# A change to a kernel

A Trainium2 kernel in raw Bass. Each change is traced through the code before it is run; then its result is given, and at the end why.

## The inputs

From the reference program:

~~~python
kernel_name = 'mk_xattn_ffn_d1_seqx_r4_38bf6c'
~~~

The reference program's inputs, by name, type and shape:

~~~text
x: float32 [4, 1024, 256]
ctx_1024: float32 [4, 154, 256]
L0_xattn_Wq: float32 [256, 256]
L0_xattn_Wk: float32 [256, 256]
L0_xattn_Wv: float32 [256, 256]
L0_xattn_Wp: float32 [256, 256]
L0_xattn_bp: float32 [256]
L0_xattn_ln_g: float32 [16]
L0_xattn_ln_b: float32 [16]
L0_ffn_W_gate_router: float32 [256, 8]
L0_ffn_expert_bias: float32 [8]
L0_ffn_Wg: float32 [8, 256, 192]
L0_ffn_Wu: float32 [8, 256, 192]
L0_ffn_Wd: float32 [8, 192, 256]
L0_ffn_Wg_s: float32 [256, 192]
L0_ffn_Wu_s: float32 [256, 192]
L0_ffn_Wd_s: float32 [192, 256]
~~~

## The kernel

This version passes the check below. Parts that the changes do not touch are left out, as marked.

~~~python
from contextlib import ExitStack
import concourse.bass as bass
from concourse import mybir
from concourse.bass import ds
import numpy as np
F32 = mybir.dt.float32
F16 = mybir.dt.float16
I32 = mybir.dt.int32
ALU = mybir.AluOpType
ACT = mybir.ActivationFunctionType
AX = mybir.AxisListType.X
P = 128
B, N, D = 4, 1024, 256
M, H, HD = 154, 16, 16
KC = D // P
GH = 4
G = H // GH
GW = GH * HD
KT = B + 1
# ... lines 20 to 28 left out
TILES = B * N // P
E, F = 8, 192
FC = 2
FP = F // FC
SLOTS = 2 * TILES + E
# ... lines 34 to 38 left out
SPARE = (SLOTS - 2 * TILES) * P
QUADS = TILES // 4
PARTS = 4
PT = TILES // PARTS
# ... lines 43 to 47 left out
BASE = 16 * QUADS // 4
def quads(eng, tiles, body):
    body(0)
    with eng.Fori(1, tiles // 4 - 1) as a:
        body(a)
    body(tiles // 4 - 1)
def more(a, tiles):
    return not (isinstance(a, int) and a == tiles // 4 - 1)
def build(nc, x, xT, ctxT, wq, wkv, wp, bp, ln_g, ln_b, centre, ident, ident16, own, wr, wgu, wd, wgu_s, wd_s, e_bias, tri_c, rev_c, reg_c, tok_c, tst_c, fill_c,
          gate_c, x2_cols, sorted_rows, out):
    ctx = ExitStack()
    with ctx:
# ... lines 60 to 63 left out
        def sem(name):
            return ctx.enter_context(nc.semaphore(name))
        def views(memory, *shapes):
            at, out_ = 0, []
            for shape in shapes:
                n_ = int(np.prod(shape))
                v_ = memory[:, at:at + n_]
                if len(shape) == 2:
                    v_ = v_.rearrange("p (a b) -> p a b", a=shape[0])
                if len(shape) == 3:
                    v_ = v_.rearrange("p (a b c) -> p a b c", a=shape[0], b=shape[1])
                out_.append(v_)
                at += n_
            return out_
# ... lines 78 to 80 left out
        wq_sb = sb("wq_sb", [P, KC, D])
        wp_sb = sb("wp_sb", [P, KC, D])
        wr_sb = sb("wr_sb", [P, KC, E])
        bp_sb = sb("bp_sb", [P, D])
        gb = sb("gb", [P, 2, HD])
        hmean = sb("hmean", [P, KC, 2, H])
        wgus_sb = sb("wgus_sb", [P, KC, 2 * F])
        wds_sb = sb("wds_sb", [P, FC, D])
        X1 = sb("X1", [P, TILES, D])
        XR = sb("XR", [P, TILES, ROW])
        LG = sb("LG", [P, TILES, E])
        X2T = sb("X2T", [P, 2, TT * D])
        experts = sb("experts", [P, KC * E * 2 * F + FC * E * D])
        attn = sb("attn", [P, 2 * CH * QH + 3 * G * QH // 2])
        scores_in = sb("scores_in", [P, 2 * G * KT * P // 2 + 2 * B * G * P // 2])
        VS = sb("VS", [P, B, H, 2 * HD])
# ... lines 97 to 102 left out
        x_in = sb("x_in", [P, 2, KC, TT * P])
# ... lines 104 to 108 left out
        route = sb("route", [P, 2 * P + 3 * E + TILES + 9 * PT * E + 8 * PT + 3 * E + 4 * PT + 2 * TILES])
# ... lines 110 to 124 left out
        KT_ = scores_in[:, 0:k_words].bitcast(F16).rearrange("p (l g n) -> p l g n", l=2, g=G)
        KR = scores_in[:, k_words:].bitcast(F16).rearrange("p (l g b n) -> p l g b n", l=2, g=G, b=B)
        scr = experts[:, :]
        khat_f, ktmp_f, kbias_f, khl_f, cen, wq_raw, wkv_sb, kss, kln, kr, gco = views(
            scr, (KT * D,), (KT * D,), (KT * D,), (2 * KT * D,), (KC, D), (KC, D), (KC, 2 * D), (KT * H,), (KT * H,), (KT * H,), (4, HD))
        khat, ktmp, kbias = (a.rearrange("p (r d) -> p r d", d=HD) for a in (khat_f, ktmp_f, kbias_f))
        khl = khl_f.bitcast(F16).rearrange("p (l t h a d) -> p l t h a d", l=2, t=KT, h=H, a=2)
        c_x, = views(XR[:, :, :].rearrange("p t r -> p (t r)"), (KC, (KT + B) * P))
        early_x = [x_in[:, 0], x_in[:, 1], OTT[:, 0, 0:KC * TT * P].rearrange("p (k t) -> p k t", k=KC)]
        wgu_sb, wd_sb = views(experts[:, :], (KC, E, 2 * F), (FC, E, D))
        (tri, ones, ebias, rev, region, tokens, ex, sc, sbias, cand, oh1, oh2, cum_a, cum_b, slot, small, carry, total, base, pos_f, pos, wts) = views(
            route[:, :], (P,), (P,), (E,), (E,), (E,), (TILES,), *[(PT, E)] * 9, (8, PT), (E,), (E,), (E,), (2, PT), (2, TILES), (2, PT))
        pos = pos.bitcast(I32)
        (tstart, gates_at, wide, etf, etile, behind, rowt, sel, w_slot, dest, gate, flags, zero, count, padded, sums, spare, spare_at) = views(
            attn[:, :], (SLOTS,), (2, SLOTS), (SLOTS, E), (SLOTS,), (SLOTS,), (SLOTS,), (SLOTS,), (3, 2), (SLOTS,), (SLOTS,), (2, SLOTS), (2, SLOTS), (ROW,), (2, E), (E,), (2, E), (2, E), (E,))
        etile = etile.bitcast(I32)
        rowt = rowt.bitcast(I32)
# ... lines 142 to 147 stand in the diff
                "p (k q) d -> p k (q d)", k=4))
        bankS = ps("bankS", [P, GH, 512])
        bankV = ps("bankV", [P, 512])
        bankD = ps("bankD", [P, 512])
        bankQ = ps("bankQ", [P, 512])
        bankR = ps("bankR", [P, 512])
        kv_in = sem("kv_in")
        kx_in = sem("kx_in")
        v_in = sem("v_in")
        x_early = [sem(f"x_early{n}") for n in range(EARLY)]
# ... lines 158 to 221 left out
        r_based = sem("r_based")
        spares = sem("spares")
        aside_n = {e_.engine: sem(f"aside{n_}") for n_, e_ in enumerate((nc.sync, nc.scalar, nc.vector, nc.gpsimd))}
        r_in = sem("r_in")
        ws_in = sem("ws_in")
        w_in = sem("w_in")
        lx_st = sem("lx_st")
        r_exp = sem("r_exp")
        r_tot = sem("r_tot")
# ... lines 231 to 237 stand in the diff
        f_xt, f_xc, f_gu, f_si, f_h, f_ht, f_hc, f_y, f_yd = (
            {k: sem(f"{k}_{n_}") for k in kinds_} for n_ in ("xt", "xc", "gu", "si", "h", "ht", "hc", "y", "yd"))
        e_dst = sem("e_dst")
        e_chain = sem("e_chain")
        y_st = [sem(f"y_st{i}") for i in range(4)]
        spare_set = sem("spare_set")
        def gate_bank(k):
            return bankS[:, k % 2, :]
        def down_bank(k):
            return bankS[:, 2 + k % 2, 0:D]
# ... lines 248 to 252 left out
        def aside(eng):
            eng.sem_inc(aside_n[eng.engine], 1)
        squares = lambda n: X2T[:, n, :] if n < 2 else nq[:, :, :, :, :].rearrange("p t g j d -> p (t g j d)")
        q_bank = lambda n: bankR[:, :] if n == 1 else bankQ[:, :]
        halves = [(hl, g) for hl in range(2) for g in range(G)]
        turn_bank = [bankS[:, 3, :], bankV[:, :], bankD[:, :]]
        key_bank = bankS[:, 0:3, :].rearrange("p b n -> p (b n)")[:, 0:KT * D]
        value_bank = [bankS[:, 3, :], bankV[:, :], bankD[:, :]]
# ... lines 261 to 263 left out
        def _(sp):
            for k in range(KC):
                sp.dma_start(wkv_sb[:, k], wkv[k * P:(k + 1) * P]).then_inc(kv_in, 16)
            for dst, src in ((cen, centre), (wq_raw, wq)):
                sp.dma_start(dst, src.rearrange("(k p) n -> p k n", p=P)).then_inc(wq_in, 16)
            for k in range(KC):
                sp.dma_start(c_x[:, k, 0:KT * P], ctxT[k * P:(k + 1) * P, 0:KT * P]).then_inc(kx_in, 16)
            for dst, src in ((gb[:, 0, :], ln_g.partition_broadcast(P)), (gb[:, 1, :], ln_b.partition_broadcast(P)),
                             (own_sb[:], own), (id16[:], ident16)):
                sp.dma_start(dst, src).then_inc(g_in, 16)
            sp.dma_start(X1[:, 0:EARLY * TT, :], x_t[:, 0:EARLY * TT]).then_inc(x_rows[0], 16)
            for k in range(KC):
                sp.dma_start(c_x[:, k, KT * P:], ctxT[k * P:(k + 1) * P, KT * P:]).then_inc(v_in, 16)
            for dst, src in ((bp_sb[:], bp.partition_broadcast(P)), (id32[:], ident), (wp_sb[:], wp.rearrange("(k p) n -> p k n", p=P)),
                             (wr_sb[:], wr.rearrange("(k p) n -> p k n", p=P))):
                sp.dma_start(dst, src).then_inc(c_in, 16)
            for b, (t0, t1) in enumerate(((EARLY * TT, 16), (16, TILES))):
                sp.dma_start(X1[:, t0:t1, :], x_t[:, t0:t1]).then_inc(x_rows[b + 1], 16)
            for dst, src in ((tri, tri_c[0]), (ones, tri_c[1]), (ebias, e_bias.partition_broadcast(P)), (rev, rev_c), (region, reg_c), (carry, reg_c),
# ... lines 283 to 289 stand in the diff
                sp.dma_start(x2_cols[m], X2T[:, m % 2, :]).then_inc(x2t_st[m % 2], 16)
            sp.wait_ge(kr_set, GH)
            sp.wait_ge(v_rows, 4)
            sp.wait_ge(v_rest, 4)
            sp.wait_ge(k_u, 1)
            sp.wait_ge(kt_rd, len(halves))
            for k in range(KC):
                sp.dma_start(wgu_sb[:, k], wgu[k * P:(k + 1) * P]).then_inc(w_in, 16)
            for k in range(FC):
                sp.dma_start(wd_sb[0:FP, k], wd[k * FP:(k + 1) * FP]).then_inc(w_in, 16)
# ... lines 300 to 311 stand in the diff
            sp.wait_ge(pv_ready, UNITS)
            for dst, src in ((tstart, tst_c), (gates_at, gate_c), (zero, fill_c[0])):
                sp.dma_start(dst, src).then_inc(t_in, 16)
            load_shared(1)
            for k, m in enumerate(late):
                sp.wait_ge(l_xs, k + 1)
                sp.dma_start(x2_cols[m], X2T[:, k, :]).then_inc(lx_st, 16)
            for a in range(2, QUADS - 1):
                load_shared(a)
            sp.wait_ge(lx_st, 16 * len(late))
            load_shared(QUADS - 1)
            for i in range(4):
                sp.wait_ge(scat[i], 16 * ((2 * TILES + E) // 4))
            sp.wait_ge(routed, 1)
            sp.wait_ge(nowhere_set, 16)
            def load_rows(a):
                for h in range(2):
                    if not isinstance(a, int) or a >= 1:
                        sp.wait_ge(f_xt["e"], 2 * a + (h - 1))
                        sp.wait_ge(e_dst, 2 * a + (h - 1))
                    aside(sp)
                    for k in (2 * h, 2 * h + 1):
                        at = sp.value_load(rowt[0:1, ds(4 * a + k, 1)], min_val=0, max_val=ROWS // P - 1)
                        sp.dma_start(x_row[:, k], sorted_rows[ds(at, 1), :, :].rearrange("o p r -> p (o r)")).then_inc(f_ld["e"][h], 16)
            quads(sp, SLOTS, load_rows)
            for i in range(4):
                sp.wait_ge(y_st[i], BASE + 4 * SLOTS)
        @block.gpsimd
        def _(pool):
# ... lines 341 to 354 left out
            pool.tensor_tensor(kbias, khat, gco[:, 1, :].unsqueeze(1).to_broadcast([P, KT * H, HD]), ALU.mult).then_inc(k_bp, 1)
# ... lines 356 to 375 left out
            for j in range(GH):
                rows = slice(32 * j, 32 * j + 32)
                if j >= 1:
                    pool.wait_ge(kr_set, j)
                pool.tensor_copy(KR[rows, :, :, :, 32 * j:32 * j + 32].rearrange("p l g b r -> p (l g) b r"),
                                 KT_[rows, :, :, B * P:].rearrange("p l g (b r) -> p (l g) b r", b=B)).then_inc(kr_set, 1)
            def biased(m):
                pool.wait_ge(qv_ready, m + 1)
                pool.tensor_tensor(X1[:, TT * m:TT * m + TT], X1[:, TT * m:TT * m + TT],
                                   bp_sb[:, :].unsqueeze(1).to_broadcast([P, TT, D]), ALU.add).then_inc(bias_done, 1)
            pool.wait_ge(kr_set, GH)
            for b in range(3):
                pool.wait_ge(x_rows[b], 16)
# ... lines 389 to 395 stand in the diff
                pool.indirect_dma_start(sorted_rows.rearrange("s p r -> (s p) r"), bass.IndirectOffsetOnAxis(ap=index, axis=0), rows, None,
                                        bounds_check=ROWS - 1, oob_is_err=False).then_inc(scat[n_scat[0] % 4], 16)
                n_scat[0] += 1
            def scattered(c, j):
                t, k = PT * c + j // 2, j % 2
                scatter(XR[:, t, :], pos[:, k, t:t + 1])
            for m in range(PIECES):
                biased(m)
                n = m + EARLY + 1
# ... lines 405 to 408 left out
                    pool.wait_ge(x2_ready, PP)
                    for j in range(4 * (m - PIECES + 5), 4 * (m - PIECES + 6)):
                        pool.wait_ge(pv_ready, UNITS // 2 + 2 + j // 2)
                        scattered(0, j)
            pool.wait_ge(placed, 2)
            pool.wait_ge(x2_ready, 2 * PP)
            for j in range(2 * PT):
                pool.wait_ge(pv_ready, UNITS - 8 + j // 2)
                scattered(1, j)
# ... lines 418 to 430 stand in the diff
            pool.wait_ge(spares, 1)
            pool.wait_ge(t_in, 16 * 3)
            for e in range(E):
                scatter(zero, spare_at[:, e:e + 1])
            set_out(QUADS - 2)
            set_out(QUADS - 1)
            pool.wait_ge(spare_set, 16)
            for k in range(4):
                pool.wait_ge(y_st[k], BASE)
            pool.wait_ge(routed, 1)
            for i in range(SLOTS):
                pool.wait_ge(f_yd["e"], i + 1)
                if i >= 3:
                    pool.wait_ge(y_st[(i - 3) % 4], BASE + 16 * ((i - 3) // 4 + 1))
                for k in range(min(i, 2)):
                    landed = pool.value_load(gate[0:1, k, i:i + 1], min_val=BASE, max_val=BASE + 4 * SLOTS)
                    pool.wait_ge(y_st[(i - 1 - k) % 4], landed)
                    aside(pool)
                pool.indirect_dma_start(out, bass.IndirectOffsetOnAxis(ap=dest[:, i:i + 1], axis=0), y_out[:, i % 4], None,
                                        bounds_check=B * N + SPARE - 1, oob_is_err=True, compute_op=ALU.add).then_inc(y_st[i % 4], 16)
        @block.scalar
        def _(act):
# ... lines 453 to 479 left out
            def value_rows(b2):
                act.wait_ge(v_rd, b2 + 1)
                act.wait_ge(v_zero, 1)
                src = value_bank[b2 % 3].rearrange("p (b h a d) -> p b h a d", b=2, a=2, d=HD)
                dst = VS[:, 2 * b2:2 * b2 + 2].rearrange("p b (h a) d -> p b h a d", a=2)
                for a_ in range(2):
                    act.activation(dst[:, :, :, a_, a_ * HD:(a_ + 1) * HD], src[:, :, :, a_, :], ACT.Copy).then_inc(v_rows, 1)
# ... lines 487 to 520 left out
            def exps(u, chunks):
# ... lines 522 to 527 left out
                for c in chunks:
                    act.wait_ge(s_ready, 2 * u + (1 if c < GH else 2))
                    act.activation(Pb[:, u % 2, c, :], bankS[:, c % GH, :], ACT.Exp,
# ... lines 531 to 586 left out
            for k, m in enumerate(late):
# ... lines 588 to 590 left out
                act.activation(late_r[:, k], late_r[:, k], ACT.Exp, scale=-0.5).then_inc(l_or, 1)
            def columns(a):
                for h in range(2):
                    act.wait_ge(f_xt["e"], 2 * a + (h + 1))
                    act.activation(x_col[:, 2 * h:2 * h + 2], row_bank(h).rearrange("p (t c) -> p t c", t=2), ACT.Copy) \
                        .then_inc(f_xc["e"], 1)
            def ffn(kind, tiles):
                def gates(a):
                    for k in range(4):
                        act.wait_ge(f_gu[kind], 4 * a + (k + 1))
# ... lines 601 to 610 stand in the diff
                act.wait_ge(x2t_st[k], 16 * (LATE // 2))
                act.activation(X2T[:, k, :], late_bank[k], ACT.Copy).then_inc(l_xs, 1)
            act.wait_ge(o_done, LATE)
            act.wait_ge(l_done, len(late))
            logit_exps(PARTS - 1)
            for a in range(1, QUADS):
                shared(a)
            columns(0)
            quads(act, SLOTS, ffn("e", SLOTS))
        @block.tensor
        def _(pe):
            def times_two(bank, width, columns, weights):
                for t in range(TT):
                    for k in range(KC):
                        last = pe.matmul(bank[:, t * width:(t + 1) * width], columns(t, k), weights[:, k, :], start=(k == 0), stop=(k == KC - 1))
                return last
            def turn_two(bank, rows):
                for t in range(TT):
                    for k in range(KC):
                        last = pe.transpose(bank[:, (t * KC + k) * P:(t * KC + k + 1) * P], rows[:, t, k * P:(k + 1) * P], id32[:, :])
                return last
            def values(b2):
                if b2 >= 3:
                    pe.wait_ge(v_rows, 2)
                for b in range(2):
                    for k in range(KC):
                        at = (2 * b2 + b + (1 if b2 >= 2 else 0)) * P
                        last = pe.matmul(value_bank[b2 % 3][:, b * D:(b + 1) * D], c_x[:, k, at:at + P],
                                         wkv_sb[:, k, D:2 * D], start=(k == 0), stop=(k == KC - 1))
# ... lines 640 to 667 left out
            for mt in range(KC):
                for k in range(KC):
                    last = pe.matmul(bankQ[:, mt * D:(mt + 1) * D], cen[:, k, mt * P:(mt + 1) * P], wq_raw[:, k, :],
                                     start=(k == 0), stop=(k == KC - 1))
# ... lines 672 to 674 left out
            for t in range(KT):
                for k in range(KC):
                    last = pe.matmul(key_bank[:, t * D:(t + 1) * D], c_x[:, k, t * P:(t + 1) * P], wkv_sb[:, k, 0:D],
                                     start=(k == 0), stop=(k == KC - 1))
# ... lines 679 to 684 left out
            pe.wait_ge(v_in, 16 * KC)
# ... lines 686 to 699 left out
            def scores(u):
# ... lines 701 to 711 left out
                for hl in range(2):
                    for j in range(GH):
                        rows = slice(32 * j, 32 * j + 32)
                        last = pe.matmul(bankS[:, j, :], KT_[rows, hl, g, b * P:(b + 1) * P], q[rows, :], start=(hl == 0), stop=(hl == 1))
                last.then_inc(s_ready, 1)
            def rest_scores(u):
# ... lines 718 to 723 left out
                for hl in range(2):
                    last = pe.matmul(bankS[:, 0, :], KR[:, hl, g, b, :], q, start=(hl == 0), stop=(hl == 1))
                last.then_inc(s_ready, 1)
            def weighted(u):
# ... lines 728 to 734 left out
                for a_ in range(2):
                    for c, (v_at, d_at) in enumerate(at):
                        pe.matmul(bankV[v_at:v_at + 32, :], VS[:, b, GH * g + 2 * c + a_, :], Pb[:, u % 2, 2 * c + a_, :], start=(a_ == 0), stop=False)
                    for c, (v_at, d_at) in enumerate(at):
                        pe.matmul(bankD[d_at:d_at + 32, :], ON[:, a_, :], Pb[:, u % 2, 2 * c + a_, :], start=(a_ == 0), stop=False)
                for c, (v_at, d_at) in enumerate(at):
                    pe.matmul(bankV[v_at:v_at + 32, :], VR[:, b, g, 32 * c:32 * c + 32], Pb[:, u % 2, GH, :], start=False, stop=True)
                for c, (v_at, d_at) in enumerate(at):
                    last = pe.matmul(bankD[d_at:d_at + 32, :], ones_r[:, 32 * c:32 * c + 32], Pb[:, u % 2, GH, :], start=False, stop=True)
                last.then_inc(pv_ready, 1)
            def out_project(m, bank):
                n = m // 2
                pe.wait_ge(pv_norm, G * n + G)
                return times_two(bank, D, lambda t, k: OTT[:, (2 * n + k) % 3, 256 * (m % 2) + t * P:256 * (m % 2) + (t + 1) * P], wp_sb)
            def logits(bank, columns):
                return times_two(bank, E, lambda t, k: columns[:, (t * KC + k) * P:(t * KC + k + 1) * P], wr_sb)
# ... lines 751 to 753 left out
            def counts(c, bank):
# ... lines 755 to 757 left out
                pe.matmul(bank[:, TT * E:TT * E + E], tri, total, start=True, stop=True)
                pe.matmul(bank[:, TT * E + E:TT * E + 2 * E], ones, total, start=True, stop=True).then_inc(r_sum, 1)
# ... lines 760 to 794 left out
            for k, m in enumerate(late):
                out_project(m, late_bank[k]).then_inc(l_y, 1)
            def expert(tile):
                return pe.value_load(etile[0:1, ds(tile, 1)], min_val=0, max_val=E - 1)
            def transposes(a, h):
                pe.wait_ge(f_ld["e"][h], 32 * a + 32)
                for t in range(2):
                    for k in range(KC):
                        last = pe.transpose(row_bank(h)[:, (t * KC + k) * P:(t * KC + k + 1) * P], x_row[:, 2 * h + t, k * P:(k + 1) * P], id32[:, :])
                last.then_inc(f_xt["e"], 1)
            def ffn(kind, tiles):
# ... lines 806 to 817 stand in the diff
                        pe.wait_ge(f_h[kind], 4 * a + (k + 1))
                        for c in range(FC):
                            last = pe.transpose((bankQ, bankR)[k % 2][0:FP, c * P:(c + 1) * P], h_in[:, k % 2, c * FP:(c + 1) * FP], id32[:, :])
                        last.then_inc(f_ht[kind], 1)
                    def down(k, e_):
                        pe.wait_ge(f_hc[kind], 4 * a + (k + 1))
# ... lines 824 to 855 stand in the diff
                turn_two(late_bank[k], XR[:, TT * m:TT * m + TT]).then_inc(l_xt, 1)
            for k, m in enumerate(late):
                pe.wait_ge(l_xs, k + 1)
                logits(late_bank[k], X2T[:, k]).then_inc(l_lg, 1)
            shared(1)
            shared(2)
            pe.wait_ge(l_done, len(late))
# ... lines 863 to 868 stand in the diff
            transposes(0, 1)
            quads(pe, SLOTS, ffn("e", SLOTS))
        @block.vector
        def _(dve):
            link_n = [0]
            def link(ins):
                link_n[0] += 1
                ins.then_inc(pre, 1)
                dve.wait_ge(pre, link_n[0])
            each = lambda a, r: a.unsqueeze(1).to_broadcast([P, r, HD])
# ... lines 879 to 881 left out
            link(dve.tensor_scalar(hmean[:, :, 0, :], hmean[:, :, 0, :], 1.0 / HD, None, ALU.mult))
            for k in range(KC):
                last = dve.tensor_tensor(v[:, k], v[:, k], hmean[:, k, 0, :].unsqueeze(2).to_broadcast([P, H, HD]), ALU.subtract)
            last.then_inc(w_h, 1)
            dve.wait_ge(wq_c, 1)
            v = bankQ[:, :].rearrange("p (k h d) -> p k h d", k=KC, d=HD)
            link(dve.tensor_reduce(hmean[:, :, 1, :], v, AX, ALU.add))
            link(dve.tensor_scalar(hmean[:, :, 1, :], hmean[:, :, 1, :], 1.0 / HD, None, ALU.mult))
            for k in range(KC):
                last = dve.tensor_tensor(wq_sb[:, k, :].rearrange("p (h d) -> p h d", d=HD), v[:, k],
                                         hmean[:, k, 1, :].unsqueeze(2).to_broadcast([P, H, HD]), ALU.subtract)
            last.then_inc(w_h, 1)
            dve.wait_ge(g_in, 16 * 4)
            link(dve.tensor_scalar(gco[:, 0:2, :], gb[:, :, :], SCALE, None, ALU.mult))
            link(dve.tensor_tensor(gco[:, 1, :], gco[:, 1, :], gb[:, 0, :], ALU.mult))
            dve.tensor_tensor(gco[:, 0, :], gco[:, 0, :], gb[:, 0, :], ALU.mult)
            link(dve.tensor_tensor(gco[:, 2, :], gb[:, 1, :], gb[:, 1, :], ALU.mult))
            link(dve.tensor_reduce(gco[:, 3, 0:1], gco[:, 2, :], AX, ALU.add))
            dve.tensor_scalar(gco[:, 3, 1:2], gco[:, 3, 0:1], SCALE, None, ALU.mult).then_inc(k_co, 1)
            dve.tensor_copy(OR_[:, :, :], own_sb[:, :].unsqueeze(2).to_broadcast([P, GH, HD]))
            def stats(t0, tiles):
                for t in range(tiles):
                    last = dve.bn_stats(xstat[:, t, :], X1[:, t0 + t, :])
                link(last)
                for t in range(tiles):
                    last = dve.bn_aggr(xmv[:, t, :], xstat[:, t, :])
                link(last)
                link(dve.tensor_scalar(qeps[:, 0:tiles], xmv[:, 0:tiles, 1], EPS, EPS, ALU.add, ALU.mult))
            def spreads(n, at):
# ... lines 911 to 914 left out
                for t in range(TT):
                    last = dve.tensor_scalar(qss[:, n % 2, t * H:(t + 1) * H], qss[:, n % 2, t * H:(t + 1) * H], 1.0 / HD,
                                             qeps[:, at + t:at + t + 1], ALU.mult, ALU.add)
                last.then_inc(qv_ready, 1)
            def queries(n):
# ... lines 920 to 923 left out
                dve.tensor_tensor(nq_h, q_bank(n).rearrange("p (h d) -> p h d", d=HD),
                                  qr[:, n % 2].unsqueeze(2).to_broadcast([P, TT * H, HD]), ALU.mult).then_inc(nq_ready, 1)
# ... lines 926 to 932 left out
            def value_rest(b2):
                dve.wait_ge(v_rd, b2 + 3)
                for b in range(2):
                    dve.tensor_tensor(VR[:, 2 * b2 + b].rearrange("p g (j d) -> p g j d", d=HD),
                                      value_bank[(b2 + 2) % 3][:, b * D:(b + 1) * D].rearrange("p (g j d) -> p g j d", g=G, d=HD),
                                      own_sb[:, :].unsqueeze(1).unsqueeze(3).to_broadcast([P, G, GH, HD]), ALU.mult).then_inc(v_rest, 1)
            dve.wait_ge(k_sq, 1)
            link(dve.tensor_reduce(kss, ktmp, AX, ALU.add))
            dve.tensor_scalar(kss, kss, 1.0 / HD, EPS, ALU.mult, ALU.add).then_inc(k_ss, 1)
# ... lines 942 to 944 left out
            dve.tensor_tensor(khat, key_bank.rearrange("p (r d) -> p r d", d=HD), kr.unsqueeze(2).to_broadcast([P, KT * H, HD]), ALU.mult) \
# ... lines 946 to 948 left out
            link(dve.tensor_tensor(ktmp, khat, each(gco[:, 0, :], KT * H), ALU.mult))
# ... lines 950 to 964 left out
            dve.tensor_scalar(kss, kss, float(HD), 1e-30, ALU.mult, ALU.add).then_inc(gu_in, 1)
# ... lines 966 to 974 left out
            link(dve.tensor_scalar(guard[:, 2:3], guard[:, 1:2], -1.0, GUARD, ALU.mult, ALU.add))
# ... lines 976 to 982 left out
            def norm(u):
# ... lines 984 to 988 left out
                link(dve.tensor_tensor(rec[:, 1], bankD[:, :], rec[:, 0], ALU.mult))
                link(dve.scalar_tensor_tensor(out=rec[:, 1], in0=rec[:, 1], scalar=-2.0, in1=rec[:, 0], op0=ALU.add, op1=ALU.mult))
                for at in (0, GW):
                    dve.scalar_tensor_tensor(out=OTT[at:at + GW, (u // 2) % 3, :], in0=bankV[at:at + GW, :], scalar=-1.0,
                                             in1=rec[GW - at:2 * GW - at, 1], op0=ALU.mult, op1=ALU.mult).then_inc(pv_norm, 1)
            def added(m):
                dve.wait_ge(y_ready, m + 1)
                dve.wait_ge(bias_done, m + 1)
                xr = X1[:, TT * m:TT * m + TT]
                link(dve.tensor_tensor(xr, xr, bankR[:, :].rearrange("p (t d) -> p t d", t=TT), ALU.add))
                for t in range(TT):
                    last = dve.bn_stats(ostat[:, t, :], X1[:, TT * m + t])
# ... lines 1001 to 1005 left out
            def out_rows(m):
# ... lines 1007 to 1009 left out
                for t in range(TT):
                    last = dve.tensor_scalar(XR[:, TT * m + t, 0:D], X1[:, TT * m + t], omv[:, t, 0:1], orr[:, t:t + 1], ALU.subtract, ALU.mult)
# ... lines 1012 to 1015 left out
            tile_of = lambda a: a.unsqueeze(2).to_broadcast([P, PT, E])
            of_e = lambda a: a.unsqueeze(1).to_broadcast([P, PT, E])
# ... lines 1018 to 1024 left out
            def chosen(k):
# ... lines 1026 to 1028 left out
                link(dve.tensor_tensor(cand, cand, of_e(rev), ALU.mult))
                link(dve.tensor_reduce(small[:, 2 + k], cand, AX, ALU.max))
                link(dve.tensor_tensor(oh, cand, tile_of(small[:, 2 + k]), ALU.is_equal))
                link(dve.tensor_tensor(cand, oh, sc, ALU.mult))
                link(dve.tensor_reduce(small[:, 4 + k], cand, AX, ALU.add))
                if k == 0:
                    link(dve.scalar_tensor_tensor(out=sbias, in0=oh, scalar=-BIG, in1=sbias, op0=ALU.mult, op1=ALU.add))
            def counted(c):
# ... lines 1037 to 1050 left out
                link(dve.tensor_tensor(wts, small[:, 4:6], small[:, 7].unsqueeze(1).to_broadcast([P, 2, PT]), ALU.mult))
            def sums_of(c, bank):
                dve.wait_ge(r_sum, c + 1)
                link(dve.tensor_tensor(base, carry, bank[:, TT * E:TT * E + E], ALU.add))
                dve.tensor_tensor(carry, carry, bank[:, TT * E + E:TT * E + 2 * E], ALU.add).then_inc(r_based, 1)
            def places_of(c):
                dve.wait_ge(r_based, c + 1)
                link(dve.tensor_tensor(slot, slot, of_e(base), ALU.add))
                for k, oh in enumerate((oh1, oh2)):
                    link(dve.tensor_tensor(cand, slot, oh, ALU.mult))
# ... lines 1061 to 1064 left out
                dve.tensor_scalar(XR[:, PT * c:PT * c + PT, D + 1], small[:, 2], -1.0, float(E), ALU.mult, ALU.add).then_inc(placed, 1)
# ... lines 1066 to 1103 left out
            def moments(k, m):
                dve.wait_ge(l_y, k + 1)
                dve.wait_ge(bias_done, m + 1)
                xr = X1[:, TT * m:TT * m + TT]
                link(dve.tensor_tensor(xr, xr, late_bank[k].rearrange("p (t d) -> p t d", t=TT), ALU.add))
                for t in range(TT):
                    last = dve.bn_stats(ostat[:, t, :], X1[:, TT * m + t])
# ... lines 1111 to 1115 left out
            def rows_of(k, m):
                dve.wait_ge(l_or, k + 1)
                for t in range(TT):
                    last = dve.tensor_scalar(XR[:, TT * m + t, 0:D], X1[:, TT * m + t], late_mv[:, k, t, 0:1], late_r[:, k, t:t + 1],
                                             ALU.subtract, ALU.mult)
                last.then_inc(l_x2, 1)
            for k, m in enumerate(late):
                moments(k, m)
            for k, m in enumerate(late):
                rows_of(k, m)
            def spare_rows():
# ... lines 1127 to 1132 left out
                link(dve.tensor_tensor(spare[:, 0], carry, tokens[:, 0:1].to_broadcast([P, E]), ALU.add))
                link(dve.tensor_tensor(spare[:, 1], region, padded, ALU.add))
                link(dve.tensor_tensor(spare[:, 1], spare[:, 0], spare[:, 1], ALU.is_ge))
                link(dve.scalar_tensor_tensor(out=spare[:, 0], in0=spare[:, 1], scalar=float(2 * NOROW), in1=spare[:, 0], op0=ALU.mult, op1=ALU.add))
                dve.tensor_copy(spare_at, spare[:, 0]).then_inc(spares, 1)
            def tile_tables():
                a_, b_ = padded, sums[:, 0]
                for n_, step_ in enumerate((1, 2, 4)):
# ... lines 1141 to 1144 left out
                link(dve.tensor_tensor(wide, tstart.unsqueeze(2).to_broadcast([P, SLOTS, E]), ends.unsqueeze(1).to_broadcast([P, SLOTS, E]), ALU.is_ge))
                link(dve.tensor_reduce(etf, wide, AX, ALU.add))
                link(dve.tensor_tensor(wide, wide, padded.unsqueeze(1).to_broadcast([P, SLOTS, E]), ALU.mult))
                link(dve.tensor_reduce(behind, wide, AX, ALU.add))
                link(dve.tensor_tensor(behind, tstart, behind, ALU.subtract))
                for k in range(2):
                    last = dve.tensor_scalar(flags[:, k], behind, float(P * (k + 1)), 16.0, ALU.is_lt, ALU.mult)
                link(last)
                link(dve.tensor_tensor(gate, flags, gates_at, ALU.add))
                link(dve.scalar_tensor_tensor(out=behind, in0=etf, scalar=float(REGION), in1=behind, op0=ALU.mult, op1=ALU.add))
                link(dve.tensor_scalar(behind, behind, 1.0 / P, None, ALU.mult))
# ... lines 1156 to 1158 left out
            def places(a):
                for h in range(2):
                    dve.wait_ge(f_ld["e"][h], 32 * a + 32)
                    aside(dve)
                    of_row = lambda c: x_row[:, 2 * h:2 * h + 2, D + c]
                    dve.tensor_copy(dest[:, ds(4 * a + 2 * h, 2)], of_row(0))
                    dve.tensor_tensor(sel[:, 0], of_row(1), etf[:, ds(4 * a + 2 * h, 2)], ALU.is_equal).then_inc(e_chain, 1)
                    dve.wait_ge(e_chain, 4 * a + (2 * h + 1))
                    dve.tensor_tensor(sel[:, 1], sel[:, 0], of_row(2), ALU.mult)
                    dve.scalar_tensor_tensor(out=sel[:, 2], in0=sel[:, 0], scalar=-1.0, in1=of_row(3), op0=ALU.add, op1=ALU.mult).then_inc(e_chain, 1)
                    dve.wait_ge(e_chain, 4 * a + (2 * h + 2))
                    aside(dve)
                    dve.tensor_tensor(w_slot[:, ds(4 * a + 2 * h, 2)], sel[:, 1], sel[:, 2], ALU.subtract).then_inc(e_dst, 1)
            def ffn(kind, tiles):
                def four(a):
                    def inner(k):
                        dve.wait_ge(f_si[kind], 4 * a + (k + 1))
                        if k >= 2 or not isinstance(a, int) or a >= 1:
                            dve.wait_ge(f_ht[kind], 4 * a + (k - 1))
                        dve.tensor_tensor(h_in[:, k % 2], act_g[:, k], gate_bank(k)[:, F:2 * F], ALU.mult).then_inc(f_h[kind], 1)
                    def columns(k):
                        dve.wait_ge(f_ht[kind], 4 * a + (k + 1))
                        aside(dve)
# ... lines 1182 to 1198 stand in the diff
                    inner(2)
                    columns(1)
                    result(0)
                    inner(3)
                    columns(2)
# ... lines 1204 to 1214 stand in the diff
                dve.tensor_copy(LG[:, TT * m:TT * m + TT, :], late_bank[k][:, 0:TT * E].rearrange("p (t e) -> p t e", e=E)).then_inc(l_done, 1)
            scored(PARTS - 1)
            chosen(0)
            chosen(1)
            shared(1)
            counted(PARTS - 1)
            shared(2)
            sums_of(PARTS - 1, late_bank[0])
            places_of(PARTS - 1)
            spare_rows()
            shared(3)
# ... lines 1226 to 1231 stand in the diff
def kernel(**inputs):
    import concourse.bacc as _bacc
    from concourse.bass_utils import run_bass_kernel_spmd as _run
    g = {k: np.asarray(v) for k, v in inputs.items()}
    a = {}
    a["x"] = g["x"].reshape(B * N, D)
    a["xT"] = np.ascontiguousarray(a["x"].T)
    c = g["ctx_1024"].transpose(2, 0, 1)
    rest = np.zeros((D, B, 32), np.float32)
    rest[:, :, :R_] = c[:, :, P:]
    a["ctxT"] = np.ascontiguousarray(np.concatenate([c[:, :, :P].reshape(D, B * P), rest.reshape(D, P), np.tile(rest, (1, 1, GH)).reshape(D, B * P)], axis=1))
    a["wq"] = np.ascontiguousarray(g["L0_xattn_Wq"].T)
    a["wkv"] = np.ascontiguousarray(np.concatenate([g["L0_xattn_Wk"].T, g["L0_xattn_Wv"].T], axis=1))
    a["wp"] = np.ascontiguousarray(g["L0_xattn_Wp"].T)
    a["bp"] = g["L0_xattn_bp"]
    a["wr"] = g["L0_ffn_W_gate_router"]
    a["ln_g"] = g["L0_xattn_ln_g"]
    a["ln_b"] = g["L0_xattn_ln_b"]
    a["centre"] = (np.eye(D) - 1.0 / D).astype(np.float32)
    a["ident"] = np.eye(P, dtype=np.float32)
    a["ident16"] = np.eye(P, dtype=np.float16)
    part = np.arange(P)[:, None]
    a["own"] = ((part // 32 == np.arange(GH)) & (part % 32 < R_)).astype(np.float32)
# ... lines 1255 to 1262 stand in the diff
    a["rev_c"] = np.tile(np.arange(E, 0, -1, dtype=np.float32), (P, 1))
    a["reg_c"] = np.tile(np.arange(E, dtype=np.float32) * REGION, (P, 1))
    a["tok_c"] = (np.arange(TILES)[None, :] * P + row[:, None]).astype(np.float32)
    a["tst_c"] = np.tile(np.arange(SLOTS, dtype=np.float32) * P, (P, 1))
    a["fill_c"] = np.zeros((SPARE // P, P, ROW), np.float32)
    a["fill_c"][:, :, D] = NOWHERE + np.arange(SPARE).reshape(-1, P)
    i = np.arange(SLOTS)
    a["gate_c"] = np.tile(np.stack([BASE + 16 * ((i - 1) // 4), BASE + 16 * ((i - 2) // 4)]).astype(np.float32), (P, 1, 1))
    nc = _bacc.Bacc("TRN2", target_bir_lowering=False, num_devices=1)
    args = {n: nc.dram_tensor(f"in_{n}", v.shape, mybir.dt.from_np(v.dtype), kind="ExternalInput").ap() for n, v in a.items()}
    out = nc.dram_tensor("out", (B * N + SPARE, D), F32, kind="ExternalOutput").ap()
    scratch = {n: nc.dram_tensor(n, shape, F32, kind="Internal").ap() for n, shape in (
        ("x2_cols", (PIECES, P, TT * D)), ("sorted_rows", (ROWS // P, P, ROW)))}
# ... lines 1276 to 1278 left out
~~~

## The check

Each version is built for the chip and then run in the instruction-level simulator with its race detector on. The run must end, and the outputs must be finite and agree with the reference within bounds. A version can fail by a data race, a semaphore race, a deadlock, NaN or inf, wrong values, a read of memory that it has not written, or a refusal by the build. The simulator fills memory that was never written with NaN and refuses most reads of bytes that still belong to an earlier tile.

## Change 1, to the kernel above

~~~diff
--- before.py
+++ after.py
@@ -142,6 +142,7 @@
         dest = dest.bitcast(I32)
         gate = gate.bitcast(I32)
         spare_at = spare_at.bitcast(I32)
+        xs_col, hs0, hs1, gs0, gs1 = views(scores_in[:, :], (2, 4, D), (2, 4, P), (2, 2, P), (4, P), (4, P))
         x_col, act_g, h_in, h_col = views(scores_in[:, :], (4, D), (4, F), (2, F), (4, D))
         x_row, y_out = views(VS[:, :, :, :].rearrange("p b h d -> p (b h d)"), (4, ROW), (4, D)) if False else (
             views(VS[:, :, :, :].rearrange("p b h d -> p (b h d)"), (4, ROW))[0], VR[:, :, :, :].rearrange("p b g d -> p (b g) d").rearrange(
@@ -231,7 +232,13 @@
         r_sum = sem("r_sum")
         routed = sem("routed")
         scat = [sem(f"scat{i}") for i in range(4)]
-        kinds_ = ("s", "e")
+        kinds_ = ("e",)
+        s_ld = [sem(f"s_ld{h}") for h in range(2)]
+        s_gu = sem("s_gu")
+        s_si = sem("s_si")
+        s_h = sem("s_h")
+        s_y = sem("s_y")
+        s_yd = sem("s_yd")
         l_y, l_ov, l_ln, l_or, l_x2, l_xt, l_xs, l_lg, l_done = (
             sem("l_" + n_) for n_ in ("y", "ov", "ln", "or", "x2", "xt", "xs", "lg", "done"))
         f_ld = {k: [sem(f"{k}_ld{i}") for i in range(2)] for k in kinds_}
@@ -283,7 +290,7 @@
                              (tokens, tok_c)):
                 sp.dma_start(dst, src).then_inc(r_in, 16)
             sp.dma_start(sorted_rows[NOROW // P:], fill_c).then_inc(nowhere_set, 16)
-            for dst, src in ((wgus_sb[:], wgu_s.rearrange("(k p) f -> p k f", p=P)), (wds_sb[0:FP], wd_s.rearrange("(k p) d -> p k d", p=FP))):
+            for dst, src in ((wgus_sb[:], wgu_s.rearrange("(k p) f -> p k f", p=P)), (wds_sb[:], wd_s)):
                 sp.dma_start(dst, src).then_inc(ws_in, 16)
             def store(m):
                 sp.wait_ge(x2t_sb, m + 1)
@@ -300,12 +307,12 @@
             for m in range(LATE):
                 store(m)
             def load_shared(a):
+                if a >= 2:
+                    sp.wait_ge(s_gu, 3 * a - 3)
                 for h in range(2):
-                    if a >= 1:
-                        sp.wait_ge(f_gu["s"], 4 * a + (2 * h - 2))
                     if a < QUADS - 1:
                         sp.wait_ge(x2t_st[h], 16 * (a + 1))
-                    sp.dma_start(x_col[:, 2 * h:2 * h + 2], x2_cols[2 * a + h].rearrange("p (t c) -> p t c", t=2)).then_inc(f_ld["s"][h], 16)
+                    sp.dma_start(xs_col[:, a % 2, 2 * h:2 * h + 2], x2_cols[2 * a + h].rearrange("p (t c) -> p t c", t=2)).then_inc(s_ld[h], 16)
             sp.dma_start(out[B * N:].rearrange("(a p) d -> p a d", p=P), X1[:, 0:SPARE // P, :]).then_inc(spare_set, 16)
             sp.wait_ge(s_ready, 2 * UNITS)
             load_shared(0)
@@ -389,7 +396,7 @@
             pool.wait_ge(c_in, 16 * 4)
             out_t = out[0:B * N].rearrange("(t p) d -> p t d", p=P)
             def set_out(a):
-                pool.wait_ge(f_yd["s"], 4 * a + 4)
+                pool.wait_ge(s_yd, 2 * a + 2)
                 pool.dma_start(out_t[:, 4 * a:4 * a + 4], X1[:, 4 * a:4 * a + 4]).then_inc(y_st[a % 4], 16)
             n_scat = [0]
             def scatter(rows, index):
@@ -418,13 +425,13 @@
             pool.wait_ge(placed, 3)
             pool.wait_ge(x2_ready, 3 * PP)
             for j in range(2 * PT):
-                pool.wait_ge(f_gu["s"], j)
+                pool.wait_ge(s_gu, 3 * j // 4)
                 scattered(2, j)
             pool.wait_ge(placed, 4)
             pool.wait_ge(x2_ready, LATE)
             pool.wait_ge(l_x2, len(late))
             for j in range(2 * PT):
-                pool.wait_ge(f_gu["s"], min(TILES, 16 + j))
+                pool.wait_ge(s_gu, min(3 * QUADS, 12 + 3 * j // 4))
                 scattered(3, j)
                 if j in (0, 1, 2, 4, 8, 12):
                     set_out((0, 1, 2, 4, 8, 12).index(j))
@@ -601,10 +608,18 @@
                         if not isinstance(a, int) or a >= 1:
                             act.wait_ge(f_h[kind], 4 * a + (k - 3))
                         act.activation(act_g[:, k], gate_bank(k)[:, 0:F], ACT.Silu).then_inc(f_si[kind], 1)
-                    if kind == "e" and more(a, tiles):
+                    if more(a, tiles):
                         columns(a + 1)
                 return gates
-            shared = ffn("s", TILES)
+            def shared(a):
+                act.wait_ge(s_gu, 3 * a + 1)
+                if a >= 1:
+                    act.wait_ge(s_h, 2 * a - 1)
+                act.activation(gs0, bankS[:, 0, :], ACT.Silu).then_inc(s_si, 1)
+                act.wait_ge(s_gu, 3 * a + 3)
+                if a >= 1:
+                    act.wait_ge(s_h, 2 * a)
+                act.activation(gs1[0:P // 2], bankS[0:P // 2, 2, :], ACT.Silu).then_inc(s_si, 1)
             shared(0)
             for k, m in enumerate(late):
                 act.wait_ge(l_xt, k + 1)
@@ -806,12 +821,9 @@
                 def four(a):
                     def up(k, e_):
                         if k % 2 == 0:
-                            if kind == "e":
-                                pe.wait_ge(f_xc["e"], 2 * a + (k // 2 + 1))
-                            else:
-                                pe.wait_ge(f_ld["s"][k // 2], 16 * a + 16)
+                            pe.wait_ge(f_xc["e"], 2 * a + (k // 2 + 1))
                         for c in range(KC):
-                            rhs = wgu_sb[:, c, ds(e_, 1), :].rearrange("p o f -> p (o f)") if kind == "e" else wgus_sb[:, c, :]
+                            rhs = wgu_sb[:, c, ds(e_, 1), :].rearrange("p o f -> p (o f)")
                             last = pe.matmul(gate_bank(k)[:, 0:2 * F], x_col[:, k, c * P:(c + 1) * P], rhs, start=(c == 0), stop=(c == KC - 1))
                         last.then_inc(f_gu[kind], 1)
                     def turn(k):
@@ -824,32 +836,61 @@
                         if k >= 2 or not isinstance(a, int) or a >= 1:
                             pe.wait_ge(f_yd[kind], 4 * a + (k - 1))
                         for c in range(FC):
-                            rhs = wd_sb[0:FP, c, ds(e_, 1), :].rearrange("p o d -> p (o d)") if kind == "e" else wds_sb[0:FP, c, :]
+                            rhs = wd_sb[0:FP, c, ds(e_, 1), :].rearrange("p o d -> p (o d)")
                             last = pe.matmul(down_bank(k), h_col[0:FP, k, c * P:(c + 1) * P], rhs,
                                              start=(c == 0), stop=(c == FC - 1))
                         last.then_inc(f_y[kind], 1)
-                    e_ = [None] * 4
-                    if kind == "e":
-                        e_[0] = expert(4 * a)
+                    e_ = [expert(4 * a)] + [None] * 3
                     for k in range(4):
                         up(k, e_[k])
-                        if kind == "e" and k < 3:
+                        if k < 3:
                             e_[k + 1] = expert(4 * a + (k + 1))
                         if k >= 1:
                             turn(k - 1)
                         if k >= 2:
                             down(k - 2, e_[k - 2])
-                    if kind == "e" and more(a, tiles):
+                    if more(a, tiles):
                         transposes(a + 1, 0)
                     turn(3)
                     down(2, e_[2])
-                    if kind == "e" and more(a, tiles):
+                    if more(a, tiles):
                         transposes(a + 1, 1)
                     down(3, e_[3])
                 return four
             pe.wait_ge(ws_in, 16 * 2)
             pe.wait_ge(r_based, 3)
-            shared = ffn("s", TILES)
+            def shared_up(a, c):
+                if c == 0:
+                    for h in range(2):
+                        pe.wait_ge(s_ld[h], 16 * a + 16)
+                if a >= 1:
+                    if c == 0:
+                        pe.wait_ge(s_si, 2 * a - 1)
+                    else:
+                        pe.wait_ge(s_h, 2 * a - 2 + c)
+                for k in range(KC):
+                    last = pe.matmul(bankS[:, c, :], wgus_sb[:, k, c * P:(c + 1) * P], xs_col[:, a % 2, :, k * P:(k + 1) * P],
+                                     start=(k == 0), stop=(k == KC - 1))
+                last.then_inc(s_gu, 1)
+            def shared_down(a):
+                pe.wait_ge(s_h, 2 * a + 2)
+                if a >= 1:
+                    pe.wait_ge(s_yd, 2 * a)
+                banks = (bankS[:, 3, :], bankQ[:, :])
+                half = P // 2
+                for t in range(2):
+                    for r, bank in enumerate(banks):
+                        pe.matmul(bank[:, t * D:(t + 1) * D], hs0[:, a % 2, 2 * r + t], wds_sb[:, 0, :], start=True, stop=False)
+                    for r, bank in enumerate(banks):
+                        rows = slice(half * r, half * r + half)
+                        last = pe.matmul(bank[:, t * D:(t + 1) * D], hs1[rows, a % 2, t], wds_sb[rows, 1, :], start=False, stop=True)
+                last.then_inc(s_y, 1)
+            def shared(a):
+                shared_up(a, 0)
+                shared_up(a, 1)
+                if a >= 1:
+                    shared_down(a - 1)
+                shared_up(a, 2)
             shared(0)
             for k, m in enumerate(late):
                 pe.wait_ge(l_x2, k + 1)
@@ -863,6 +904,7 @@
             counts(3, late_bank[0])
             for a in range(3, QUADS):
                 shared(a)
+            shared_down(QUADS - 1)
             pe.wait_ge(w_in, 16 * (KC + FC))
             pe.wait_ge(routed, 1)
             transposes(0, 0)
@@ -1182,17 +1224,12 @@
                         dve.tensor_copy(h_col[0:FP, k], (bankQ, bankR)[k % 2][0:FP, 0:D]).then_inc(f_hc[kind], 1)
                     def result(k):
                         dve.wait_ge(f_y[kind], 4 * a + (k + 1))
-                        if kind == "s":
-                            aside(dve)
-                            xt = X1[:, ds(4 * a + k, 1), :].rearrange("p o d -> p (o d)")
-                            dve.tensor_tensor(xt, xt, down_bank(k), ALU.add).then_inc(f_yd["s"], 1)
-                        else:
-                            if not isinstance(a, int) or a >= 1:
-                                dve.wait_ge(y_st[k], BASE + 16 * a)
-                            dve.wait_ge(e_dst, 2 * a + (k // 2 + 1))
-                            aside(dve)
-                            w_k = w_slot[:, ds(4 * a + k, 1)]
-                            dve.tensor_tensor(y_out[:, k], down_bank(k), w_k.to_broadcast([P, D]), ALU.mult).then_inc(f_yd["e"], 1)
+                        if not isinstance(a, int) or a >= 1:
+                            dve.wait_ge(y_st[k], BASE + 16 * a)
+                        dve.wait_ge(e_dst, 2 * a + (k // 2 + 1))
+                        aside(dve)
+                        w_k = w_slot[:, ds(4 * a + k, 1)]
+                        dve.tensor_tensor(y_out[:, k], down_bank(k), w_k.to_broadcast([P, D]), ALU.mult).then_inc(f_yd[kind], 1)
                     inner(0)
                     inner(1)
                     columns(0)
@@ -1204,11 +1241,29 @@
                     result(1)
                     columns(3)
                     result(2)
-                    if kind == "e" and more(a, tiles):
+                    if more(a, tiles):
                         places(a + 1)
                     result(3)
                 return four
-            shared = ffn("s", TILES)
+            def shared_result(a):
+                dve.wait_ge(s_y, a + 1)
+                for r, bank in enumerate((bankS[:, 3, :], bankQ[:, :])):
+                    xt = X1[:, 4 * a + 2 * r:4 * a + 2 * r + 2]
+                    dve.tensor_tensor(xt, xt, bank.rearrange("p (t d) -> p t d", t=2), ALU.add).then_inc(s_yd, 1)
+            def shared(a):
+                half = P // 2
+                dve.wait_ge(s_gu, 3 * a + 2)
+                dve.wait_ge(s_si, 2 * a + 1)
+                if a >= 2:
+                    dve.wait_ge(s_y, a - 1)
+                dve.tensor_tensor(hs0[:, a % 2], gs0, bankS[:, 1, :].rearrange("p (t c) -> p t c", t=4), ALU.mult).then_inc(s_h, 1)
+                if a >= 1:
+                    shared_result(a - 1)
+                dve.wait_ge(s_si, 2 * a + 2)
+                for r in range(2):
+                    last = dve.tensor_tensor(hs1[half * r:half * r + half, a % 2], gs1[0:half, 2 * r:2 * r + 2],
+                                             bankS[half:P, 2, 2 * P * r:2 * P * r + 2 * P].rearrange("p (t c) -> p t c", t=2), ALU.mult)
+                last.then_inc(s_h, 1)
             shared(0)
             for k, m in enumerate(late):
                 dve.wait_ge(l_lg, k + 1)
@@ -1226,6 +1281,7 @@
             tile_tables()
             for a in range(4, QUADS):
                 shared(a)
+            shared_result(QUADS - 1)
             places(0)
             quads(dve, SLOTS, ffn("e", SLOTS))
 _OUT = (B, N, D)
@@ -1255,8 +1311,9 @@
     cat = np.concatenate([g["L0_ffn_Wg"], g["L0_ffn_Wu"]], axis=2)
     a["wgu"] = np.ascontiguousarray(cat.transpose(1, 0, 2))
     a["wd"] = np.ascontiguousarray(g["L0_ffn_Wd"].transpose(1, 0, 2))
-    a["wgu_s"] = np.concatenate([g["L0_ffn_Wg_s"], g["L0_ffn_Wu_s"]], axis=1)
-    a["wd_s"] = g["L0_ffn_Wd_s"]
+    gate, up, down = g["L0_ffn_Wg_s"], g["L0_ffn_Wu_s"], g["L0_ffn_Wd_s"]
+    a["wgu_s"] = np.ascontiguousarray(np.concatenate([gate[:, :P], up[:, :P], gate[:, P:], up[:, P:]], axis=1))
+    a["wd_s"] = np.ascontiguousarray(np.stack([down[:P], np.concatenate([down[P:], down[P:]])], axis=1))
     a["e_bias"] = g["L0_ffn_expert_bias"]
     row = np.arange(P)
     a["tri_c"] = np.stack([row[:, None] < row[None, :], np.ones((P, P), bool)]).astype(np.float32)
~~~

### Trace

Step 1. The hunks in order.
- `xs_col, hs0, hs1, gs0, gs1` become new views of `scores_in`, beside the old `x_col, act_g, h_in, h_col`.
- `kinds_` loses `"s"`; new semaphores are `s_ld[0..1]`, `s_gu`, `s_si`, `s_h`, `s_y`, `s_yd`.
- `wds_sb` is loaded whole from a 3-D `wd_s`.
- `load_shared` writes `xs_col[:, a % 2]`. Its wait becomes `s_gu >= 3a-3`, only for `a >= 2`.
- Pool: `set_out` waits on `s_yd`, and the scatter pacing waits on `s_gu`.
- Scalar, PE and DVE: `shared` is rewritten over bankS 0..3 and bankQ; the expert body drops its `kind` branches.
- Host: `wgu_s` columns and `wd_s` rows are reordered.

Step 2. Space. `scores_in` holds 2·4·5·128/2 + 2·4·4·128/2 = 2560 + 2048 = 4608 words. The views take 2048 + 1024 + 512 + 512 + 512 = 4608. They fit exactly, and `views` has a branch for three-dimensional shapes.

Step 3. Do the new views overwrite keys still in use? `KT_` and `KR` lie there. SP passes `sp.wait_ge(s_ready, 2 * UNITS)` before `load_shared(0)`, so every score matmul is over. `gs*` and `hs*` are written after `s_gu`, which PE raises after that. At the other end, `x_col` is written by `columns(0)` after `f_xt["e"] >= 1`, behind `shared_down(QUADS - 1)` on PE; the tensor page has matmuls complete in program order. Both ends are ordered.

Step 4. Data layout. Chunk 0 is gate[:128], chunk 1 is up[:128], and chunk 2 has gate[128:192] on partitions 0..63 and up[128:192] on 64..127. `hs1` half r takes `gs1[0:64, 2r:2r+2]` times `bankS[64:128, 2, 256r:256r+256]`, which is tiles 2r and 2r+1. `wds_sb[:, 1]` carries down[128:192] twice, matching each half. Tile 2r+t lands in bank r, columns t·256, and is added to `X1[4a+2r+t]`. The arithmetic agrees with the reference formula.

Step 5. PSUM groups. In `shared_down`, t=0 of a bank has its `stop` matmul before t=1 issues `start=True` there, so the cleared bits belong to a finished group. The 64-row matmuls with r=0 and r=1 write different banks. DVE's product has one SBUF and one PSUM input.

Step 6. Bank reuse, with a=1. `shared_up(1,0)` waits `s_si >= 1` (bankS 0 read). `shared_up(1,1)` waits `s_h >= 1` (bankS 1 read). `shared_up(1,2)` waits `s_h >= 2` (bankS 2 read). For a=7 these are 13, 13 and 14, the right counts. `shared_down(1)` waits `s_yd >= 2`, both results of quad 0. `hs0[a % 2]` is rewritten at a=2 after `s_y >= 1`, which is down(0). Scalar rewrites `gs0` after `s_h >= 2a-1` and `gs1` after `s_h >= 2a`. All match.

Step 7. Does the pipeline stall? PE runs up(a,0), up(a,1), down(a-1), up(a,2). DVE makes hs0(a) from `s_gu >= 3a+2`, which precedes down(a-1) on PE; then `shared_result(a-1)` gets `s_y >= a`. Totals are `s_gu` 24, `s_h` 16, `s_yd` 16. Pool's largest wait on `s_gu` is 12+11 = 23, and `set_out(7)` asks 16. No cycle appears.

Step 8. `load_shared`, removed waits. The old code, at a=1 and h=0, waited `f_gu["s"] >= 2`, raised by a matmul that had itself waited `f_ld["s"][0] >= 16`. So load 0 had landed before load 1 went out on the same semaphore. What replaces that? Only `if a >= 2: sp.wait_ge(s_gu, 3 * a - 3)`.

Step 9. Buffer reuse under that wait: at a=2, `s_gu >= 3` means all three chunks of quad 0 have read slot 0. At a=7, 18 covers quads 0..5. The bytes of a reused slot are guarded.

Step 10. The count on `s_ld[h]` is a separate question. SP issues `load_shared(0)`, then waits `pv_ready >= UNITS`, issues the table loads, and issues `load_shared(1)`. Nothing there waits for `s_ld` or for anything derived from load 0 landing; `pv_ready` comes from attention. The two DMAs `xs_col[:, 0, 0:2]` and `xs_col[:, 1, 0:2]` can be in flight together, both with `.then_inc(s_ld[0], 16)`. PE waits `pe.wait_ge(s_ld[h], 16 * a + 16)`, which is 16 at a=0.

Step 11. The Trainium skill's page "DMA: Bandwidth & Descriptors" says a DMA's 16 comes from engines finishing separately, and that with two DMAs in flight on one semaphore the later one's increments can fill the earlier one's count. It asks for one semaphore per slot in flight. So 16 may be met by part of load 0 plus part of load 1, with slot 0 incomplete. Being on one SP queue does not help: the same page denies completion order.

Step 12. Does it heal later? Load 2 needs `s_gu >= 3`, only quad 0's work. Load 1 may still be open, since PE asks for `s_ld >= 32` only at `shared_up(1, 0)`. So loads 1 and 2 share the count for the wait of 32. In general loads a and a+1 overlap, since load a+1 waits only for quad a-1's chunks. The fault recurs through every quad.

Step 13. Remaining places. `act.activation(gs0, bankS[:, 0, :], ...)` pairs [P,4,128] with [P,512], and `shared_up` pairs a [P,512] output with a [P,4,128] moving operand. Counts are equal at 512 elements, but the Trainium skill does not say whether the builder compares shapes, so a refusal keeps a small weight. `late_bank` and `row_bank` are left out; whether bankQ is among them cannot be judged here.

Step 14. Weighing. The deciding fault is the shared `s_ld[h]`: a wait of 16 that increments from two unordered DMAs can meet, present in the program order itself. It would also let PE read unlanded bytes, but the ambiguous wait is the cause. A refusal over shapes would come earlier but is much less supported. The forecast is a semaphore race on `s_ld`.

Verdict before the run: it fails with a semaphore race (chance of passing: 12 in 100).

### Result

The version failed with a semaphore race.

~~~text
SemaphoreRace: PE (I-5081) waits for semaphore $192 s_ld0 >= 16, which can be met by SP (I-121) (incremented it to 16) and also by SP (I-129) (incremented it to 32): on hardware the wait may pass after either.
~~~

## Trying a fix

Steps 10 to 12 found this. The message's `s_ld0 >= 16` is PE's wait at a=0; SP's increments to 16 and 32 come from `load_shared(0)` and `load_shared(1)`, h=0. Both `s_ld0` and `s_ld1` need a separate semaphore for each `xs_col` slot.

~~~diff
--- before.py
+++ after.py
@@ -234,5 +234,5 @@
         scat = [sem(f"scat{i}") for i in range(4)]
         kinds_ = ("e",)
-        s_ld = [sem(f"s_ld{h}") for h in range(2)]
+        s_ld = [sem(f"s_ld{n_}") for n_ in range(4)]
         s_gu = sem("s_gu")
         s_si = sem("s_si")
@@ -313,5 +313,5 @@
                     if a < QUADS - 1:
                         sp.wait_ge(x2t_st[h], 16 * (a + 1))
-                    sp.dma_start(xs_col[:, a % 2, 2 * h:2 * h + 2], x2_cols[2 * a + h].rearrange("p (t c) -> p t c", t=2)).then_inc(s_ld[h], 16)
+                    sp.dma_start(xs_col[:, a % 2, 2 * h:2 * h + 2], x2_cols[2 * a + h].rearrange("p (t c) -> p t c", t=2)).then_inc(s_ld[2 * (a % 2) + h], 16)
             sp.dma_start(out[B * N:].rearrange("(a p) d -> p a d", p=P), X1[:, 0:SPARE // P, :]).then_inc(spare_set, 16)
             sp.wait_ge(s_ready, 2 * UNITS)
@@ -863,5 +863,5 @@
                 if c == 0:
                     for h in range(2):
-                        pe.wait_ge(s_ld[h], 16 * a + 16)
+                        pe.wait_ge(s_ld[2 * (a % 2) + h], 16 * (a // 2) + 16)
                 if a >= 1:
                     if c == 0:
~~~

Loads a and a+2 now share a semaphore. Load a+2 waits for `s_gu >= 3a+3`, which PE raises after its wait for load a, so its increment is ordered after the counted ones. Each semaphore ends at 64, matching PE's wait of 64 at a=6 and a=7. Two more semaphores are fewer than the change dropped. A bank conflict in a left-out line, or wrong values that the first message hid, remains the main risk. Chance of passing: 85 in 100.

The patched version passed the check.

The run confirms that the patched version passes with a semaphore per slot and half. It did not test `s_ld0` and `s_ld1` apart, nor was the version run on a chip. The patch cures the fault: loads `a` and `a + 1` may still be in flight together, but they no longer raise one semaphore. It adds no wait and gives up no part of the change; it costs two semaphores. No printed line shows another place to mend.

## Why change 1 failed

The rule behind the message: a wait for at least a count must not be reachable by an increment that is ordered neither after the wait nor after the increments it counted. In the passing kernel `f_gu["s"] >= 4 * a + (2 * h - 2)` held load 1 until matmuls behind PE's wait on load 0 had run.

The Trainium skill's DMA page reports stale reads on trn2 from such sharing, so a chip could compute on unlanded `xs_col` bytes.

The trace in hindsight. Steps 10 to 12 decided it, on the right cause.

Step 8, "raised by a matmul that had itself waited": `f_gu["s"] >= 2` is raised by `up(1)`, which has no load wait; `up(0)`, ahead of it on PE, had waited.

Step 12, "The fault recurs through every quad": no load follows load 7, so the wait of 128 takes all eight loads on that half's semaphore and is not ambiguous; quads 0 to 6 are exposed.

Step 13 left two points open: the builder's rule on shapes, and bankQ, over left-out lines. The patched version keeps both, so the check accepts them.

To carry over. When loads are double-buffered, check that the next load's issue waits on something implying the previous load's count was seen in full; otherwise a wait that counts only some of the loads in flight together needs them on separate semaphores, for example one per buffer slot, with the next load into a slot ordered after the wait for the last. A wait for the total of all the loads on a semaphore may share it.
